# A change to a kernel

A Trainium2 kernel in raw Bass. Each change is traced through the code before it is run; then its result is given, and at the end why.

## The inputs

From the reference program:

~~~python
kernel_name = 'mk_metaformer_d1_conv_nhwc256_r4_1f0901'
~~~

The reference program's inputs, by name, type and shape:

~~~text
x: float32 [1, 128, 32, 64]
L0_conv_protein_pair: float32 [1, 128, 128, 64]
L0_conv_compound_pair: float32 [1, 32, 32, 64]
L0_conv_z_mask: float32 [1, 128, 32, 1]
L0_conv_ln_w: float32 [64]
L0_conv_ln_b: float32 [64]
L0_conv_lnc_w: float32 [32]
L0_conv_lnc_b: float32 [32]
L0_conv_g1_w: float32 [32, 64]
L0_conv_g1_b: float32 [32]
L0_conv_g2_w: float32 [32, 64]
L0_conv_g2_b: float32 [32]
L0_conv_l1_w: float32 [32, 64]
L0_conv_l1_b: float32 [32]
L0_conv_l2_w: float32 [32, 64]
L0_conv_l2_b: float32 [32]
L0_conv_eg_w: float32 [64, 64]
L0_conv_eg_b: float32 [64]
L0_conv_las_w: float32 [64, 32]
L0_conv_las_b: float32 [64]
L0_ffn_W_gat: float32 [64, 16]
L0_ffn_att_src: float32 [4, 4]
L0_ffn_att_dst: float32 [4, 4]
L0_ffn_b_gat: float32 [16]
L0_ffn_ln_gamma: float32 [16]
L0_ffn_ln_beta: float32 [16]
L0_ffn_W1: float32 [4, 64, 128]
L0_ffn_b1: float32 [4, 128]
L0_ffn_W2: float32 [4, 128, 64]
L0_ffn_b2: float32 [4, 64]
L0_ffn_edge_index: int32 [2, 262144]
~~~

## The kernel

This version passes the check below. Parts that the changes do not touch are left out, as marked.

~~~python
from contextlib import ExitStack
from itertools import count
import concourse.bass as bass
from concourse import mybir
from concourse.alu_op_type import AluOpType as ALU
F32 = mybir.dt.float32
BF16 = mybir.dt.bfloat16
I32 = mybir.dt.int32
ACT = mybir.ActivationFunctionType
AX = mybir.AxisListType
P = 128
NC = 32
# ... lines 13 to 16 left out
HEADS, EXPERTS = 4, 4
HF = HEADS * EXPERTS
ROW = HF + 2 * HEADS
HIDDEN = 2 * E
EDGES = 262144
EC = EDGES // P
OWNED = NC * NODES
NONE = -1.0e30
# ... lines 25 to 27 left out
SLOTS = 176
# ... lines 29 to 37 left out
CH3, TAKE3 = 128, 48
NCH3 = EC // CH3
W3 = NCH3 * TAKE3
KEEP3, REST3 = 30, 32
WH = NCH3 * KEEP3 + REST3
SWEEP = 4
SWEEPS = NCH3 // SWEEP
LISTED = SWEEP * KEEP3
# ... lines 46 to 52 left out
OV = 7
OVN = OV * P
# ... lines 55 to 58 left out
CHUNKS = ((0, 24), (24, 32))
XT, CT = NC, NC * NC // P
TILES = XT + CT + P
# ... lines 62 to 64 left out
class Tally:
    def __init__(self, sem):
        self.sem, self.n = sem, 0
    def up(self):
        self.n += 1
        return 1
def build(nc, x, pp, comp, edges, early, biases, late, out, force_general=False):
# ... lines 72 to 74 left out
    def sem(name):
        return ctx.enter_context(nc.semaphore(name))
# ... lines 77 to 148 left out
    clamped = carve(stage_c[:, SLOTS * ROW:6400])(EC)
    c3_ = carve(stage_c[:, SLOTS * ROW:6400])
    agg_in = c3_(NC, ROW)
    fin = c3_(8, NC, HEADS)
# ... lines 153 to 157 left out
    feat_i = sb("feat_i", [P, 2], I32)
# ... lines 159 to 177 left out
    before = sb("before", [P, EXPERTS, EXPERTS])
# ... lines 179 to 194 left out
        part = late_w[:, late_at[0]:late_at[0] + n]
# ... lines 196 to 201 left out
    stats = sb("stats", [P, 5 * TILES])
    tsum, tmean, tssq, tstd, trstd = (stats[:, n * TILES:(n + 1) * TILES] for n in range(5))
# ... lines 204 to 211 left out
    rows = sb("rows", [P, NC, ROW])
    last_row = sb("last_row", [P, ROW])
    number_i, outer_i, middle_i, inner_i = (xnT[:, n, :].bitcast(I32) for n in range(4))
# ... lines 215 to 225 stand in the diff
    rest2 = stage_c[:, FEATS * SENT // 2:FEATS * SENT // 2 + P * (8 - KEEP2)]
    recv = sb("recv", [P, SLOTS + 2])
    local = sb("local", [P, SLOTS])
# ... lines 229 to 231 left out
    dslot = sb("dslot", [P, HEADS, SLOTS])
# ... lines 233 to 238 left out
    e_over, adst_over = edge_room(OV, HEADS), edge_room(OV, HEADS)
    rank_over, key_over, place_over = edge_room(OV), edge_room(OV), edge_room(OV)
    over_i = [edge_room(OV).bitcast(I32) for _ in range(5)]
# ... lines 242 to 249 stand in the diff
    last = sb("last", [P, SLOTT])
    histo = sb("histo", [P, 64])
    same_pair = sb("same_pair", [P, P])
# ... lines 253 to 256 left out
    hid = sb("hid", [P, 2, 4, P])
    hids = [hid, owner_w[:, :, :].rearrange("p a b -> p (a b)").bitcast(F32).rearrange("p (b t n) -> p b t n", b=2, t=4)]
    x_room = xnT[:, :, :].rearrange("p a b -> p (a b)")
# ... lines 260 to 267 stand in the diff
    over_sums = t_room[:, 0:NC * ROW].rearrange("p (j f) -> p j f", j=NC)
    pre = h_room[:, 0:NC * ROW].rearrange("p (j f) -> p j f", j=NC)
    yt = tT[:, :, :, :].rearrange("p b t n -> p b (t n)")
    squares = [squares_a, hid[:, :, :, :].rearrange("p b t n -> p (b t n)")]
    hatt = squares_a.rearrange("p (s j f) -> p s j f", s=2, j=NC)
# ... lines 273 to 279 left out
    over_adst = banks[:, 0:OVN].rearrange("p (t l h) -> p t l h", t=OV, l=NC)
    over_row = banks[0:4, 1024:1024 + OVN]
# ... lines 282 to 285 left out
    per_key_ps = bank[4][:, P:P + 64]
    missing_ps = bank[5][:, 256:257]
    vec, act_, pool_ = sem("vec"), sem("act"), sem("pool")
    x_in, edges_in, comp_in, early_in = sem("x_in"), sem("edges_in"), sem("comp_in"), sem("early_in")
    bias_landed, late_in, weights_scaled = sem("bias_landed"), sem("late_in"), sem("weights_scaled")
    pp_in = [sem(f"pp_in{n}") for n in range(P // GT)]
    consts = sem("consts")
    bias_made, bias_copied = sem("bias_made"), sem("bias_copied")
    diagonals_zero = sem("diagonals_zero")
    summed, centered, squared, sumsq, normed = sem("summed"), sem("centered"), sem("squared"), sem("sumsq"), sem("normed")
    std_x, std_rest, rstd, var2_x, std2_x = sem("std_x"), sem("std_rest"), sem("rstd"), sem("var2_x"), sem("std2_x")
    turned, copied, projected, sigmoided, bank_read = sem("turned"), sem("copied"), sem("projected"), \
        sem("sigmoided"), sem("bank_read")
    scratch_free = sem("scratch_free")
    masked_ab, bdc_ready, blocks_done, nb_centered, nb_squared, nb_sumsq, nb_std, nb_ready = (
        sem(n) for n in ("masked_ab", "bdc_ready", "blocks_done", "nb_centered", "nb_squared", "nb_sumsq", "nb_std",
                         "nb_ready"))
    xn_centered, xn_squared, xn_sumsq, xn_std, xn_ready, gat_done, rows_ready, rows_stored, last_in = (
        sem(n) for n in ("xn_centered", "xn_squared", "xn_sumsq", "xn_std", "xn_ready", "gat_done",
                         "rows_ready", "rows_stored", "last_in"))
    keys_ready, keys_counted, feats_ready, feats_stored, feats_in, shown, keys_taken = (
        sem(n) for n in ("keys_ready", "keys_counted", "feats_ready", "feats_stored", "feats_in", "shown",
                         "keys_taken"))
    recv_sorted, recv_turned, flags_ready, last_copied = (
        sem(n) for n in ("recv_sorted", "recv_turned", "flags_ready", "last_copied"))
    of_node_ready, of_node_turned, of_slot_copied, adst_ready, adst_done, adst_copied = (
        sem(n) for n in ("of_node_ready", "of_node_turned", "of_slot_copied", "adst_ready", "adst_done",
                         "adst_copied"))
    gates_ready, weighed_last, rs_ready, resets_made, resets_copied, room_consts = (
        sem(n) for n in ("gates_ready", "weighed_last", "rs_ready", "resets_made", "resets_copied", "room_consts"))
    sel_ready, over_listed, adst_own_in, over_placed, over_rows_done, over_adst_read, token_copied = (
        sem(n) for n in ("sel_ready", "over_listed", "adst_own_in", "over_placed", "over_rows_done", "over_adst_read",
                         "token_copied"))
    over_scored, over_turned, over_max_ready, over_exp, spread_ready, spread_used, over_copied = (
        sem(n) for n in ("over_scored", "over_turned", "over_max_ready", "over_exp", "spread_ready", "spread_used",
                         "over_copied"))
# ... lines 322 to 328 stand in the diff
    gathered = [sem(f"gathered{n}") for n in range(len(BLOCKS))]
    over_gathered = sem("over_gathered")
    onehots_ready, hist_used, hist_copied, hist_summed, counting_ready = (
        sem(n) for n in ("onehots_ready", "hist_used", "hist_copied", "hist_summed", "counting_ready"))
    hidden_done, gelued, y_done, y_copied = sem("hidden_done"), sem("gelued"), sem("y_done"), sem("y_copied")
    yt_copied, y_turned = sem("yt_copied"), sem("y_turned")
    fin_wanted, fin_done, out_ready, out_stored = sem("fin_wanted"), sem("fin_done"), sem("out_ready"), sem("out_stored")
    gen_out_ready = sem("gen_out_ready")
    groups = [(0, GT), (GT, GT), (XT, CT)] + [(XT + CT + GT * n, GT) for n in range(P // GT)]
    def v3(ap, inner):
        return ap.rearrange("p (a b) -> p a b", b=inner)
# ... lines 340 to 342 left out
    gen_blank, gen_state, gen_edges, gen_idx, gen_score, gen_others, gen_exp, gen_exped, gen_payload = (
        sem(f"gen_{n}") for n in ("blank", "state", "edges", "idx", "score", "others", "exp", "exped", "payload"))
    gen_tick = sem("gen_tick")
    gen_in = [sem(f"gen_in{n}") for n in range(3)]
    gen_same, gen_summed, gen_row, gen_written, gen_mask, gen_steps, gen_back, gen_zero = (
        sem(f"gen_{n}") for n in ("same", "summed", "row", "written", "mask", "steps", "back", "zero"))
# ... lines 349 to 377 left out
    LAST_OF = (7, 11)
    ROWS_AFTER = 0
# ... lines 380 to 386 stand in the diff
    def onehot_of(b, h):
        return onehot[:, b % 2, h] if b < OHB - 1 else onehot_rest[:, h]
# ... lines 389 to 407 left out
    def _(sp):
# ... lines 409 to 451 left out
    def _(pool):
# ... lines 453 to 527 left out
        g.tensor_copy(count_k, count_i[:, :].unsqueeze(2).to_broadcast([P, 64, REP])).then_inc(counting_ready, 1)
        pool.wait_ge(bank_read, NX + NCP + NPR)
        g.memset(adst_block, 0.0).then_inc(room_consts, 1)
        g.iota(number_n, [[1, OVN]], base=0, channel_multiplier=0).then_inc(pool_, t.up())
        g.iota(over_ni[:, :], [[P, OV]], base=0, channel_multiplier=1).then_inc(pool_, t.up())
        g.memset(below[:, :], 1.0).then_inc(pool_, t.up())
# ... lines 534 to 540 stand in the diff
        pool.wait_ge(pool_, t.n)
        pool.sem_inc(room_consts)
        pool.wait_ge(rows_stored, 16)
# ... lines 544 to 557 left out
        with pool.If(pool.value_load(flag[0:1, 0:1], min_val=0, max_val=1) > 0):
# ... lines 559 to 564 left out
            with pool.Fori(0, EC) as step:
                pool.wait_ge(gen_idx, step + 1)
# ... lines 567 to 580 left out
    def _(act):
        a_ = nc.scalar
# ... lines 583 to 615 left out
        a_.activation(dst_next, edst, ACT.Identity, bias=limits[:, 0:1])
        act.wait_ge(sumsq, 2)
        a_.activation(xr[:, 0], tssq[:, 0:XT], ACT.Sqrt, bias=eps[:, 0:1], scale=1.0 / E).then_inc(std_x, 1)
        a_.activation(clamped, esrc, ACT.Sign, bias=limits[:, 1:2]).then_inc(act_, t.up())
# ... lines 620 to 623 left out
        a_.activation(dst_ok, edst, ACT.Sign, bias=limits[:, 2:3], scale=-1.0).then_inc(act_, t.up())
# ... lines 625 to 627 left out
        a_.activation(yscratch, work, ACT.Sign, accum_out=counts[:, 0:1]).then_inc(keys_counted, 1)
# ... lines 629 to 636 left out
        a_.activation(yscratch, clamped, ACT.Sign, accum_out=counts[:, 3:4]).then_inc(keys_counted, 1)
# ... lines 638 to 729 left out
        def exponential(n):
            a, b = span(n)
            act.wait_ge(shifted, n + 1)
            a_.activation(gath[:, a:b, HF:HF + HEADS], e_edge[n % 2][:, 0:4 * (b - a)].rearrange("p (c h) -> p c h", h=HEADS),
                          ACT.Exp).then_inc(exps_done, 1)
# ... lines 735 to 737 left out
        def copy_sums(n):
            act.wait_ge(sums_done, n + 1)
            for o in range(2 if n >= SHARED_FROM else 4):
                a_.activation(block_home(n, o), block_sums(n, o), ACT.Copy).then_inc(sums_copied, 1)
        def copy_over_sums():
            act.wait_ge(spread_used, OV)
            a_.activation(over_sums.rearrange("p (q j) f -> p q (j f)", q=2),
                          banks[:, 0:1024].rearrange("p (q s) -> p q s", q=2)[:, :, 0:NC * ROW // 2], ACT.Copy) \
                .then_inc(over_copied, 1)
        wanted = Tally(fin_wanted)
        def fin_exponential(ap):
            wanted.up()
            act.wait_ge(fin_wanted, wanted.n)
            a_.activation(ap, ap, ACT.Exp).then_inc(fin_done, 1)
        spare = count()
        def load_table(function):
            n = next(spare)
            a_.activation(nstat[:, 5, n:n + 1], eps[:, 0:1], function)
        def weigh(a, b, chunk, e):
            act.wait_ge(gates_ready, chunk + 1)
            for j in range(a, b):
                ins = a_.activation((prods[:, 2, j] if e == 2 else outt[:, j]), yexp[:, e, j, :], ACT.Copy,
                                    scale=fin[:, 3, j, e:e + 1])
            ins.then_inc(weighed_last, 1)
        def chunk_activations(a, b):
            js = slice(a, b)
            fin_exponential(fin[:, 0:2, js])
# ... lines 765 to 770 stand in the diff
        for k in range(PAIRS_F):
            gelu(k)
            if k >= 1:
# ... lines 774 to 780 left out
            if k - 1 in AT_OF_SLOT:
                for g in range(2):
                    copy_of_slot(2 * AT_OF_SLOT.index(k - 1) + g)
            if k - 1 == AT_ADST:
                copy_adst()
            if k - 1 in AT_RESETS:
                copy_resets(AT_RESETS.index(k - 1))
        copy_yt(PAIRS_F - 1)
        copy_y(PAIRS_F - 2)
        copy_y(PAIRS_F - 1)
        load_table(ACT.Exp)
# ... lines 792 to 799 stand in the diff
        exponential(2)
        copy_sums(2)
        fin_exponential(fin[:, 0:3])
        chunk_activations(*CHUNKS[0])
        weigh(*CHUNKS[0], 0, 2)
        exponential(3)
        weigh(*CHUNKS[0], 0, 3)
        copy_sums(3)
        exponential(4)
        copy_sums(4)
        chunk_activations(*CHUNKS[1])
        weigh(*CHUNKS[1], 1, 3)
        act.wait_ge(flag_ready, 1)
        with act.If(act.value_load(flag[0:1, 0:1], min_val=0, max_val=1) > 0):
            with act.Fori(0, EC) as step:
                act.wait_ge(gen_exp, step + 1)
                a_.activation(expo, expo, ACT.Exp).then_inc(gen_exped, 1)
# ... lines 817 to 820 left out
    def _(pe):
        p_ = nc.tensor
# ... lines 823 to 983 left out
        def histogram(b):
            pe.wait_ge(onehots_ready, b + 1)
            high, low = (onehot_of(b, h).rearrange("p k (a c) -> p (k a) c", a=2) for h in range(2))
            pairs = list_width(b) // 2
            for c in range(pairs):
                mm = p_.matmul(pair_ps, high[:, :, c], low[:, :, c], start=(b == 0 and c == 0),
                               stop=(b == OHB - 1 and c == pairs - 1), skip_group_check=True)
            mm.then_inc(hist_used, 1)
# ... lines 992 to 1044 left out
        def turn_scores(n):
            a, b = span(n)
            g, part = rows_of(n)
            pe.wait_ge(scored, n + 1)
            if n == 0:
                pe.wait_ge(adst_copied, 1)
            p_.matmul(score_ps[part, :], e_edge[n % 2][:, 0:4 * (b - a)], ident[:, :], start=True, stop=True,
                      skip_group_check=True).then_inc(scores_turned, 1)
# ... lines 1053 to 1061 left out
        def sum_edges(n):
            a, b = BLOCKS[n]
            pe.wait_ge(payload_ready, n + 1)
            if n == 0:
                pe.wait_ge(over_adst_read, 1)
            elif n == 1:
                pe.wait_ge(over_max_ready, 1)
            elif n == 2:
                pe.wait_ge(over_copied, 1)
            else:
                pe.wait_ge(sums_copied, 4 * 2)
            for j in range(a, b):
                mm = p_.matmul(bank[SUM_BANKS[n][(j - a) // 4]][:, 4 * ROW * ((j - a) % 4):4 * ROW * ((j - a) % 4) + 4 * ROW],
                               of_node[:, P * j:P * j + P], gath[:, 4 * j:4 * j + 4, :].rearrange("p c f -> p (c f)"),
                               start=True, stop=True)
            mm.then_inc(sums_done, 1)
        def turn_over_scores():
            pe.wait_ge(over_scored, 1)
            pe.wait_ge(token_copied, 1)
            for n in range(OV):
                mm = p_.matmul(over_row[:, P * n:P * n + P], e_over[:, n, :], ident[:, :], start=True, stop=True)
            mm.then_inc(over_turned, 1)
        def turn_over_maxima():
            pe.wait_ge(over_max_ready, 1)
            for which, source in enumerate((over_max, over_lm)):
                for n in range(OV):
                    mm = p_.matmul(over_back[which][:, n, :], source[:, P * n:P * n + P], ident[0:4, 0:4], start=True, stop=True)
            mm.then_inc(over_turned, 1)
        def sum_over():
            pe.wait_ge(sums_copied, 4)
            for n in range(OV):
                pe.wait_ge(spread_ready, n + 1)
                for q in range(2):
                    mm = p_.matmul(bank[q][:, 0:NC * ROW // 2], over_part[:, n].rearrange("p o l -> p (o l)"),
                                   spread[n % len(spread)][:, 16 * q:16 * q + 16, :].rearrange("p j f -> p (j f)"),
                                   start=(n == 0), stop=(n == OV - 1), skip_group_check=True)
                mm.then_inc(spread_used, 1)
        pe.wait_ge(bank_read, NX + NCP + NPR + NLAS)
        hidden(0)
        for k in range(PAIRS_F):
# ... lines 1102 to 1110 left out
            if k in AT_OF_SLOT:
                for g in range(2):
                    turn_of_node(2 * AT_OF_SLOT.index(k) + g)
            if k == AT_SELECT:
                list_over()
            if k == AT_ADST:
# ... lines 1117 to 1145 stand in the diff
        p_.matmul(missing_ps, ones_col[:, :], counts[:, 4:5], start=False, stop=True).then_inc(missing_summed, 1)
        sum_edges(2)
        turn_scores(3)
        turn_maxima(3)
        sum_edges(3)
        turn_scores(4)
        turn_maxima(4)
        sum_edges(4)
        pe.wait_ge(flag_ready, 1)
        with pe.If(pe.value_load(flag[0:1, 0:1], min_val=0, max_val=1) > 0):
            pe.wait_ge(gen_blank, 1)
            with pe.Fori(0, EC) as step:
                pe.wait_ge(gen_idx, step + 1)
                p_.matmul(bank[0][:, 0:P], dst1.to_broadcast([P, P]), ident[:, :], start=True, stop=True).then_inc(gen_same, 1)
                pe.wait_ge(gen_score, step + 1)
# ... lines 1161 to 1164 left out
                pe.wait_ge(gen_payload, step + 1)
                p_.matmul(bank[2][:, 0:HEADS + HF], same, payload, start=True, stop=True).then_inc(gen_summed, 1)
    @block.vector
    def _(dve):
        v = nc.vector
        t = Tally(vec)
# ... lines 1171 to 1184 left out
        def settle():
            dve.wait_ge(vec, t.n)
        dve.wait_ge(numbers, 2)
        v.tensor_single_scalar(feat_i[:, 1:2], feat_i[:, 0:1], FEATS - 1, ALU.bitwise_and).then_inc(vec, t.up())
        for part, by, mask_ in ((outer_i, 5, 3), (middle_i, 3, 3), (inner_i, 0, 3), (low_number, 2, 1)):
# ... lines 1190 to 1193 left out
        for part, digit, middle in ((outer_f, outer_i, -2.0), (middle_f, middle_i, -2.0)):
# ... lines 1195 to 1197 left out
        for n, (number, op, factor) in enumerate(((0.0, ALU.is_equal, -1.0), (1.0, ALU.is_equal, 2.0), (2.0, ALU.is_equal, 2.0),
                                                  (3.0, ALU.is_equal, 2.0), (4.0, ALU.is_equal, -1.0), (4.5, ALU.is_ge, 1.0))):
# ... lines 1200 to 1202 left out
        for part, square_ in ((outer_f, square_f), (middle_f, square_2), (inner_f, square_3)):
# ... lines 1204 to 1216 left out
        def compact(source, dest, width, chunks, take, first=None, between=None, rounds=None):
            for r in rounds or range(take // 8):
                for c in range(chunks):
                    if r:
                        dve.wait_ge(vec, t.n - chunks + 1)
                    v.max(dest[:, take * c + 8 * r:take * c + 8 * r + 8], source[:, width * c:width * (c + 1)]) \
                        .then_inc(vec, t.up())
                if between is not None:
                    between(2 * r)
                if r == 0 and first is not None:
                    first()
                if r < take // 8 - 1:
                    for c in range(chunks):
                        dve.wait_ge(vec, t.n - chunks + 1)
                        part = source[:, width * c:width * (c + 1)]
                        v.match_replace(part, dest[:, take * c + 8 * r:take * c + 8 * r + 8], part, 0.0) \
                            .then_inc(vec, t.up())
                    if between is not None:
                        between(2 * r + 1)
            settle()
# ... lines 1237 to 1349 left out
        for r in range(REST1 // 8):
            eight = sent[:, NCH1 * KEEP1 + 8 * r:NCH1 * KEEP1 + 8 * r + 8]
# ... lines 1352 to 1366 left out
        for part, by, mask_ in ((outer, 15, 3), (middle, 13, 3), (low_i, 12, 1), (top_i, 5, 0x1F000)):
            v.tensor_scalar(part, keyi[:, 0], by, mask_, ALU.arith_shift_right, ALU.bitwise_and).then_inc(vec, t.up())
        for part, bits in ((mid_i, 0xF00), (bottom_i, 0xFF)):
            v.tensor_single_scalar(part, keyi[:, 0], bits, ALU.bitwise_and).then_inc(vec, t.up())
        settle()
        for part, digit, centre in ((outer_at, outer, -2.0), (middle_at, middle, -2.0)):
# ... lines 1373 to 1378 left out
        for n, part in enumerate((outer_at, middle_at, inner_at)):
            v.tensor_scalar(feats[:, 1 + n], part, PENALTY, None, ALU.mult).then_inc(vec, t.up())
        v.scalar_tensor_tensor(far, outer_at, PENALTY, outer_at, ALU.mult, ALU.mult).then_inc(vec, t.up())
        for part in (middle_at, inner_at):
# ... lines 1383 to 1422 left out
        def update(m):
# ... lines 1424 to 1427 left out
            js = slice(8 * m, 8 * m + 8)
# ... lines 1429 to 1431 left out
            v.tensor_tensor(xin[:, js, :], xin[:, js, :], sig[:, js, 0:E], ALU.add).then_inc(vec, t.up())
        def token_center():
            settle()
            v.tensor_reduce(nstat[:, 0], xin[:, :, :], AX.X, ALU.add).then_inc(vec, t.up())
# ... lines 1436 to 1438 left out
        def token_squares(b):
            dve.wait_ge(xn_squared, b + 1)
            ins = v.tensor_reduce(nstat[:, 1, 16 * b:16 * b + 16], v3(squares[b], E), AX.X, ALU.add)
# ... lines 1442 to 1450 left out
        def node_row_parts():
            dve.wait_ge(gat_done, 1)
            v.tensor_copy(rows[:, :, 0:HF], v3(bank[6][:, :], HF)).then_inc(vec, t.up())
            settle()
            for n in range(2):
                v.tensor_tensor(hatt[:, n], rows[:, :, 0:HF], att[:, n, :].unsqueeze(1).to_broadcast([P, NC, HF]), ALU.mult) \
                    .then_inc(vec, t.up())
# ... lines 1458 to 1469 stand in the diff
                compound_diagonals()
            elif m == AT_SUM:
# ... lines 1472 to 1478 left out
            elif m in AT_UPDATE:
                update(AT_UPDATE.index(m))
            elif m == AT_TOKENS:
                token_center()
            elif m in AT_TOKEN_SQUARES:
                token_squares(AT_TOKEN_SQUARES.index(m))
# ... lines 1485 to 1488 left out
        per_row = v3(coll, 8)
        v.tensor_copy(v3(rest2, 8 - KEEP2), per_row[:, :, KEEP2:8]).then_inc(vec, t.up())
        v.tensor_copy(v3(cand2[:, 0:P * KEEP2], KEEP2), per_row[:, :, 0:KEEP2]).then_inc(vec, t.up())
        settle()
        for r in range(REST2 // 8):
            eight = cand2[:, P * KEEP2 + 8 * r:P * KEEP2 + 8 * r + 8]
            v.max(eight, rest2).then_inc(vec, t.up())
# ... lines 1496 to 1530 left out
        v.tensor_tensor(excess[:, 1:2], recv[:, SLOTS:SLOTS + 1], excess[:, 0:1], ALU.add).then_inc(vec, t.up())
        v.tensor_scalar(over_sel, iota_n, recv[:, SLOTS:SLOTS + 1], None, ALU.is_ge).then_inc(vec, t.up())
        settle()
        v.scalar_tensor_tensor(over_sel, iota_n, excess[:, 1:2], over_sel, ALU.is_lt, ALU.mult).then_inc(sel_ready, 1)
        v.memset(rs[:, 0, 0:1], NONE).then_inc(vec, t.up())
        v.tensor_scalar(rs[:, 0, 1:SLOTT], last[:, 0:SLOTT - 1], NONE, None, ALU.mult).then_inc(vec, t.up())
        v.tensor_scalar(rs[:, 1, :], last[:, :], NONE, None, ALU.mult).then_inc(vec, t.up())
        settle()
        v.engine_nop().then_inc(rs_ready, 1)
        v.tensor_scalar(counts[:, 5:6], excess[:, 1:2], float(OVN), None, ALU.min).then_inc(vec, t.up())
        v.tensor_scalar(excess[:, 2:3], recv[:, SLOTS:SLOTS + 1], float(OVN), None, ALU.min).then_inc(vec, t.up())
        v.tensor_scalar(counts[:, 1:2], counts[:, 1:2], float(SLOTT), None, ALU.min).then_inc(vec, t.up())
        settle()
        v.tensor_tensor(counts[:, 5:6], counts[:, 5:6], excess[:, 2:3], ALU.subtract).then_inc(vec, t.up())
        v.tensor_tensor(counts[:, 2:3], counts[:, 0:1], counts[:, 1:2], ALU.subtract).then_inc(vec, t.up())
# ... lines 1546 to 1549 left out
        v.tensor_tensor(counts[:, 2:3], counts[:, 2:3], counts[:, 5:6], ALU.subtract).then_inc(vec, t.up())
        def over_choice():
            chosen = work[:, 0:OV * MORE].rearrange("p (t k) -> p t k", t=OV)
            owner_i, ph_i, jj_i, key_i, pl_i = over_i
            dve.wait_ge(over_listed, 1)
            v.tensor_tensor(rank_over, over_n[:, :], over_keys[:, :, MORE], ALU.subtract).then_inc(vec, t.up())
            v.tensor_copy(owner_i, over_keys[:, :, MORE + 1]).then_inc(vec, t.up())
            settle()
# ... lines 1558 to 1564 stand in the diff
            v.tensor_reduce(key_over, chosen, AX.X, ALU.add).then_inc(vec, t.up())
            settle()
            v.tensor_scalar(key_i, key_over, -1.0, None, ALU.add).then_inc(vec, t.up())
            settle()
# ... lines 1569 to 1590 stand in the diff
            settle()
            v.tensor_single_scalar(cdigit[:, 0:n], cidx[:, 0:n], 6, ALU.arith_shift_right).then_inc(vec, t.up())
            v.tensor_single_scalar(cdigit[:, n:2 * n], cidx[:, 0:n], 63, ALU.bitwise_and).then_inc(vec, t.up())
            settle()
            v.tensor_scalar(digit16[:, 0:2 * n], cdigit[:, 0:2 * n], float(FIRST_K), None, ALU.add).then_inc(vec, t.up())
            settle()
# ... lines 1597 to 1606 stand in the diff
                settle()
                if r < REST3 // 8 - 1:
                    v.match_replace(rest, eight, rest, 0.0).then_inc(vec, t.up())
                    settle()
            digits(rest_top, SWEEPS, REST3)
        def onehots(b):
            if b >= 2:
                dve.wait_ge(hist_used, b - 1)
            n, whole = list_width(b), digit_ps.bitcast(BF16)
            for h in range(2):
                at = 2 * LISTED * (b // 2) + (LISTED * h + OHC * (b % 2) if b < OHB - 1 else REST3 * h)
                every_k = whole[:, at:at + n].rearrange("p (a c) -> p a c", a=2).unsqueeze(1)
                ins = v.tensor_tensor(onehot_of(b, h).rearrange("p k (a c) -> p k a c", a=2),
                                      every_k.to_broadcast([P, 64, 2, n // 2]),
                                      count_k[:, :, 0:n // 2].unsqueeze(2).to_broadcast([P, 64, 2, n // 2]), ALU.is_equal)
            ins.then_inc(onehots_ready, 1)
        def edges_scores(n):
            a, b = span(n)
            e = e_edge[n % 2][:, 0:4 * (b - a)]
            dve.wait_ge(gathered[n], 16 * (b - a))
            if n == 0:
                dve.wait_ge(adst_copied, 1)
            v.tensor_tensor(e.rearrange("p (c h) -> p c h", h=HEADS), gath[:, a:b, HF:HF + HEADS], adst_edge[:, a:b, :],
                            ALU.add).then_inc(vec, t.up())
            settle()
            v.scalar_tensor_tensor(e, e, 0.2, e, ALU.mult, ALU.max).then_inc(scored, 1)
        def edges_maxima(n):
            g, part = rows_of(n)
            dve.wait_ge(scores_turned, n + 1)
            if n == 0:
                dve.wait_ge(resets_copied, 2)
            v.tensor_tensor_scan(fwd_max[part, :], resets[part, g, 0, :], score_ps[part, :], NONE, ALU.add, ALU.max) \
                .then_inc(vec, t.up())
            settle()
            v.tensor_tensor_scan(seg_max[n % 2][part, ::-1], resets[part, g, 1, ::-1], fwd_max[part, ::-1], NONE, ALU.add,
                                 ALU.max).then_inc(max_ready, 1)
        def edges_payload(n):
            a, b = span(n)
            e = e_edge[n % 2][:, 0:4 * (b - a)]
            top_ = max_ps[:, 0:4 * (b - a)]
            dve.wait_ge(max_turned, n + 1)
            v.tensor_tensor(e, e, top_, ALU.subtract).then_inc(shifted, 1)
            if n == 0:
                dve.wait_ge(last_copied, 1)
            v.tensor_tensor(gath[:, a:b, HF + HEADS:ROW], top_.rearrange("p (c h) -> p c h", h=HEADS),
                            wide(last_t[:, a:b], HEADS), ALU.mult).then_inc(vec, t.up())
            settle()
            dve.wait_ge(exps_done, n + 1)
            msg = gath[:, a:b, 0:HF].rearrange("p l (h e) -> p l h e", h=HEADS)
            v.tensor_tensor(msg, msg, gath[:, a:b, HF:HF + HEADS].unsqueeze(3).to_broadcast([P, b - a, HEADS, EXPERTS]),
                            ALU.mult).then_inc(payload_ready, 1)
# ... lines 1658 to 1661 left out
        def over_places():
            dve.wait_ge(over_placed, 1)
            v.tensor_tensor(over_part, over_l[:, :, :].unsqueeze(2).to_broadcast([P, OV, 4, NC]),
                            over_h[:, :, :].unsqueeze(3).to_broadcast([P, OV, 4, NC]), ALU.mult).then_inc(vec, t.up())
            dve.wait_ge(over_rows_done, 1)
            room = over_tmp.rearrange("p (t l h) -> p t l h", t=OV, l=NC)
            v.tensor_tensor(room, over_adst, over_l[:, :, :].unsqueeze(3).to_broadcast([P, OV, NC, HEADS]), ALU.mult) \
                .then_inc(over_adst_read, 1)
# ... lines 1670 to 1683 stand in the diff
            v.tensor_tensor(e_over, gath[:, SLOTT:SLOTT + OV, HF:HF + HEADS], adst_over, ALU.add).then_inc(vec, t.up())
            settle()
            v.scalar_tensor_tensor(e_over, e_over, 0.2, e_over, ALU.mult, ALU.max).then_inc(over_scored, 1)
        def over_maxima():
            dve.wait_ge(over_turned, 1)
            v.tensor_tensor_scan(over_fwd, fwd_reset, over_row, NONE, ALU.add, ALU.max).then_inc(vec, t.up())
            settle()
            v.tensor_tensor_scan(over_max[:, ::-1], rev_reset[:, ::-1], over_fwd[:, ::-1], NONE, ALU.add, ALU.max) \
                .then_inc(vec, t.up())
            settle()
            v.scalar_tensor_tensor(over_lm, rev_reset, -1.0, over_max, ALU.is_lt, ALU.mult).then_inc(over_max_ready, 1)
        def over_payload():
            dve.wait_ge(over_turned, 2)
            v.tensor_tensor(e_over, e_over, over_back[0], ALU.subtract).then_inc(over_scored, 1)
# ... lines 1698 to 1702 left out
        def over_spread():
            settle()
            for n in range(OV):
                if n >= len(spread):
                    dve.wait_ge(spread_used, n - len(spread) + 1)
                v.tensor_tensor(spread[n % len(spread)], wide(over_j[:, n, :], ROW),
                                gath[:, SLOTT + n, :].unsqueeze(1).to_broadcast([P, NC, ROW]), ALU.mult) \
                    .then_inc(spread_ready, 1)
        def hist_counts():
            dve.wait_ge(hist_used, OHB)
            v.tensor_scalar(histo[:, :], pair_ps[:, 0:P:2], odd[:, 0:1], None, ALU.mult).then_inc(vec, t.up())
            settle()
            v.scalar_tensor_tensor(histo[:, :], pair_ps[:, 1:P:2], odd[:, 1:2], histo[:, :], ALU.mult, ALU.add) \
                .then_inc(hist_copied, 1)
            dve.wait_ge(hist_copied, 1)
            v.tensor_reduce(nstat[:, 0, 0:1], histo[:, :], AX.X, ALU.add).then_inc(vec, t.up())
            settle()
            v.tensor_scalar(counts[:, 4:5], nstat[:, 0, 0:1], -1.0, None, ALU.mult).then_inc(missing_ready, 1)
# ... lines 1721 to 1765 left out
        def chunk_gates(a, b):
            js, m = slice(a, b), b - a
            whole, part, both = agg_in[:, js, :], pre[:, js, :], fin[:, 0:2, js]
            def per_head(n):
                return fin[:, n, js].unsqueeze(3).to_broadcast([P, m, HEADS, EXPERTS])
            def every_token(n):
                return gat_aff[:, n, :].unsqueeze(1).to_broadcast([P, m, HF])
            settle()
            v.tensor_scalar(fin[:, 0, js], whole[:, :, HF:HF + HEADS], 0.5, NONE, ALU.is_lt, ALU.mult).then_inc(vec, t.up())
            settle()
            v.tensor_tensor(fin[:, 0, js], fin[:, 0, js], whole[:, :, HF + HEADS:ROW], ALU.add).then_inc(vec, t.up())
            settle()
            v.tensor_tensor(fin[:, 2, js], fin[:, 0, js], part[:, :, HF + HEADS:ROW], ALU.max).then_inc(vec, t.up())
            settle()
            v.tensor_tensor(fin[:, 0, js], fin[:, 0, js], fin[:, 2, js], ALU.subtract).then_inc(vec, t.up())
            v.tensor_tensor(fin[:, 1, js], part[:, :, HF + HEADS:ROW], fin[:, 2, js], ALU.subtract).then_inc(vec, t.up())
            settle()
            v.engine_nop().then_inc(fin_wanted, want.up())
            dve.wait_ge(fin_done, want.n)
            v.tensor_tensor(fin[:, 4, js], whole[:, :, HF:HF + HEADS], fin[:, 0, js], ALU.mult).then_inc(vec, t.up())
            v.tensor_tensor(fin[:, 5, js], part[:, :, HF:HF + HEADS], fin[:, 1, js], ALU.mult).then_inc(vec, t.up())
            v.tensor_tensor(heads(hatt[:, 0, js]), heads(whole[:, :, 0:HF]), per_head(0), ALU.mult).then_inc(vec, t.up())
            v.tensor_tensor(heads(hatt[:, 1, js]), heads(part[:, :, 0:HF]), per_head(1), ALU.mult).then_inc(vec, t.up())
            dve.wait_ge(vec, t.n - 2)
            v.scalar_tensor_tensor(fin[:, 5, js], fin[:, 5, js], 1e-16, fin[:, 4, js], ALU.add, ALU.add).then_inc(vec, t.up())
            settle()
            v.reciprocal(fin[:, 6, js], fin[:, 5, js]).then_inc(vec, t.up())
            agg, other_ = hatt[:, 0, js], hatt[:, 1, js]
            v.tensor_tensor(agg, agg, other_, ALU.add).then_inc(vec, t.up())
            settle()
            v.tensor_tensor(heads(agg), heads(agg), per_head(6), ALU.mult).then_inc(vec, t.up())
            settle()
            v.tensor_tensor(agg, agg, every_token(0), ALU.add).then_inc(vec, t.up())
            settle()
            v.tensor_reduce(nstat[:, 0, js], agg, AX.X, ALU.add).then_inc(vec, t.up())
# ... lines 1801 to 1813 stand in the diff
            score, top, gate, sel = fin[:, 2, js], nstat[:, 0, js], fin[:, 3, js], fin[:, 5, js]
            v.tensor_tensor(score, fin[:, 1, js], wide(nstat[:, 3, js], EXPERTS), ALU.mult).then_inc(vec, t.up())
# ... lines 1816 to 1821 left out
            larger, equal = heads(agg), heads(other_)
            v.tensor_reduce(top, score, AX.X, ALU.max).then_inc(vec, t.up())
# ... lines 1824 to 1826 left out
            v.tensor_tensor(gate, score, wide(top, EXPERTS), ALU.subtract).then_inc(fin_wanted, want.up())
# ... lines 1828 to 1833 left out
            v.tensor_reduce(fin[:, 4, js], larger, AX.X, ALU.add).then_inc(vec, t.up())
            settle()
            v.tensor_scalar(sel, fin[:, 4, js], 1.5, None, ALU.is_lt).then_inc(vec, t.up())
            settle()
            dve.wait_ge(fin_done, want.n)
            v.tensor_tensor(gate, gate, sel, ALU.mult).then_inc(vec, t.up())
            settle()
            v.tensor_reduce(nstat[:, 1, js], gate, AX.X, ALU.add).then_inc(vec, t.up())
            settle()
            v.reciprocal(nstat[:, 3, js], nstat[:, 1, js]).then_inc(vec, t.up())
            settle()
            v.tensor_tensor(gate, gate, wide(nstat[:, 3, js], EXPERTS), ALU.mult).then_inc(gates_ready, gated.up())
            dve.wait_ge(gates_ready, gated.n)
        def product(a, b, e):
            js = slice(a, b)
            v.tensor_tensor(prods[:, e, js, :], yexp[:, e, js, :], wide(fin[:, 3, js, e], E), ALU.mult).then_inc(vec, t.up())
# ... lines 1850 to 1855 left out
        def add_weighed(a, b, parts, ready):
            settle()
            dve.wait_ge(weighed_last, parts)
            v.tensor_tensor(outt[:, a:b], outt[:, a:b], prods[:, 2, a:b], ALU.add).then_inc(vec, t.up())
            settle()
# ... lines 1861 to 1904 stand in the diff
        dve.wait_ge(last_in, 16)
        settle()
        own_part()
# ... lines 1908 to 1926 stand in the diff
        chunk_gates(*CHUNKS[1])
        for e in range(3):
            product(*CHUNKS[1], e)
        add_products(*CHUNKS[1])
        add_input(*CHUNKS[1])
        add_weighed(*CHUNKS[1], 3, out_ready)
        with dve.If(dve.value_load(flag[0:1, 0:1], min_val=0, max_val=1) > 0):
            n0 = Tally(gen_steps)
            dve.wait_ge(out_stored, 16 * len(CHUNKS))
# ... lines 1936 to 1943 left out
            v.memset(agg_in[:, :, HF + HEADS:ROW], NONE).then_inc(gen_blank, 1)
            dve.wait_ge(gen_edges, 32)
            v.tensor_scalar(gen_plain, gen_src, float(LAST), None, ALU.min).then_inc(gen_steps, n0.up())
            dve.wait_ge(gen_steps, n0.n)
            v.scalar_tensor_tensor(gen_keys, gen_dst, float(NODES), gen_plain, ALU.mult, ALU.add) \
                .then_inc(gen_steps, n0.up())
            dve.wait_ge(gen_steps, n0.n)
            v.tensor_scalar(gen_plain, gen_dst, float(NODES), None, ALU.is_lt).then_inc(gen_steps, n0.up())
# ... lines 1952 to 2065 left out
~~~

## The check

Each version is built for the chip and then run in the instruction-level simulator with its race detector on. The run must end, and the outputs must be finite and agree with the reference within bounds. A version can fail by a data race, a semaphore race, a deadlock, NaN or inf, wrong values, a read of memory that it has not written, or a refusal by the build. The simulator fills memory that was never written with NaN and refuses most reads of bytes that still belong to an earlier tile.

## Change 1, to the kernel above

~~~diff
--- before.py
+++ after.py
@@ -215,11 +215,11 @@
     outer_f, middle_f, inner_f, square_f, square_2, square_3, pf = (xnT[:, n, :] for n in range(4, 11))
     low_number = xnT[:, 11, :].bitcast(I32)
     work = xn[:, :, :].rearrange("p j e -> p (j e)")
-    ccand = stats[:, 0:W3]
     cidx, cdigit = work[:, 0:LISTED].bitcast(I32), work[:, 128:128 + 2 * LISTED].bitcast(I32)
     digit16 = work[:, 384:384 + LISTED].bitcast(BF16)
     rest, rest_top = work[:, 3 * WH:3 * WH + NCH3 * (TAKE3 - KEEP3)], work[:, 512:512 + REST3]
     cand1 = sb("cand1", [P, W1])
+    taken = [part[:, SWEEP * TAKE3 * n:SWEEP * TAKE3 * (n + 1)] for part in (cand1, stats) for n in range(2)]
     sent = sb("sent", [P, SENT])
     senti = sb("senti", [P, 3, SLOTS], I32)
     cand2 = sb("cand2", [P, W2])
@@ -242,8 +242,8 @@
     token_over = edge_room(OV)
     excess = edge_room(3)
     row_i, turned_i, idx = (senti[:, n] for n in range(3))
-    e_edge = [cand1[:, 128 * n:128 * n + 128] for n in range(2)]
-    fwd_max = cand1[:, 256:384]
+    e_edge = [stats[:, 384 + 128 * n:384 + 128 * n + 128] for n in range(2)]
+    fwd_max = stats[:, 640:768]
     seg_max = [cand2[:, 128 * n:128 * n + 128] for n in range(2)]
     rs = sent[:, 0:P].bitcast(BF16).rearrange("p (s q) -> p s q", s=2)
     adst_block = psig[:, :, :, :].rearrange("p a b c -> p (a b c)").rearrange("p (j o h) -> p j o h", j=NC, o=4)
@@ -260,8 +260,9 @@
     h_room = hid[:, :, :, :].rearrange("p b t n -> p (b t n)")
     w_room = owner_w[:, :, :].rearrange("p a b -> p (a b)").bitcast(F32)
     t_room = tT[:, :, :, :].rearrange("p b t n -> p (b t n)")
-    fwd_reset, over_tmp, over_fwd = x_room[0:4, 0:OVN], x_room[:, 1024:1024 + OVN], x_room[0:4, 1024:1024 + OVN]
-    rev_reset, token_row, over_lm = h_room[0:4, 0:OVN], w_room[0:4, 0:OVN], w_room[0:4, 0:OVN]
+    token_step, over_tmp, over_fwd = x_room[0:4, 0:OVN + 1], x_room[:, 1024:1024 + OVN], x_room[0:4, 1024:1024 + OVN]
+    fwd_reset, rev_reset = token_step[:, 0:OVN], token_step[:, 1:OVN + 1]
+    token_row, over_lm = w_room[0:4, 0:OVN], w_room[0:4, 0:OVN]
     over_max = t_room[0:4, 0:OVN]
     spread = [room[:, 0:NC * ROW].rearrange("p (j f) -> p j f", j=NC)
               for room in (x_room, x_room[:, 1024:2048], t_room, h_room, w_room)]
@@ -322,7 +323,7 @@
     scored, scores_turned, max_ready, max_turned, shifted, exps_done, payload_ready, sums_done, sums_read, sums_copied = (
         sem(n) for n in ("scored", "scores_turned", "max_ready", "max_turned", "shifted", "exps_done", "payload_ready",
                          "sums_done", "sums_read", "sums_copied"))
-    clamped_parts = sem("clamped_parts")
+    clamped_parts, swept = sem("clamped_parts"), sem("swept")
     numbers, row_weights, owners_ready = sem("numbers"), sem("row_weights"), sem("owners_ready")
     missing_ready, missing_summed, flag_ready, idx_ready = (
         sem(n) for n in ("missing_ready", "missing_summed", "flag_ready", "idx_ready"))
@@ -380,7 +381,10 @@
     AT_RECV, AT_FLAGS, AT_SELECT, AT_ADST, AT_RESETS = 2, 5, 7, 10, (11, 12)
     AT_OF_SLOT = (6, 7, 8, 9)
     ADST_SPREAD = 3
-    HISTOGRAM_AT = (12, 14)
+    HISTOGRAM_AT = {9: (0, 1), 12: (2,), 13: (3,)}
+    SWEEP_OPS = 4 + 8 * (TAKE3 // 8 - 1)
+    SWEPT_AT = {4: 3, 5: 6, 6: 4, 7: 4, 8: 2, 11: 3, 12: 2, 13: 2, 14: 2, 15: 2, 16: 2, 17: 2, 18: 2, 34: 5, 36: 8, 38: 2,
+                58: 2, 59: 2, 60: 2, 61: 2}
     TURNED_TO = (7, 5)
     def list_width(b):
         return OHC if b < OHB - 1 else REST3
@@ -534,7 +538,7 @@
         pool.wait_ge(pool_, t.n)
         g.tensor_copy(iota_n, number_n).then_inc(pool_, t.up())
         g.tensor_copy(over_n[:, :], over_ni[:, :]).then_inc(pool_, t.up())
-        g.tensor_copy(recv[:, SLOTS + 1:SLOTS + 2], feat_i[:, 0:1]).then_inc(pool_, t.up())
+        g.tensor_scalar(recv[:, SLOTS + 1:SLOTS + 2], feat_i[:, 0:1], float(-P), None, ALU.add).then_inc(pool_, t.up())
         g.tensor_copy(ident_h[:, :, :], wide(ident[:, :], HEADS)).then_inc(pool_, t.up())
         g.affine_select(out=below[:, :], in_=below[:, :], compare_op=ALU.is_gt, fill=0.0, base=0, pattern=[[1, P]],
                         channel_multiplier=-1).then_inc(pool_, t.up())
@@ -765,6 +769,9 @@
             load_table(ACT.Sqrt)
             wanted.up()
             act.wait_ge(fin_wanted, wanted.n)
+            a_.activation(hatt[:, 1, js], hatt[:, 0, js], ACT.Square).then_inc(fin_done, 1)
+            wanted.up()
+            act.wait_ge(fin_wanted, wanted.n)
             a_.activation(nstat[:, 2, js], nstat[:, 1, js], ACT.Sqrt, bias=eps[:, 1:2], scale=1.0 / HF).then_inc(fin_done, 1)
             load_table(ACT.Exp)
             fin_exponential(fin[:, 3, js])
@@ -792,8 +799,8 @@
         act.wait_ge(over_rows_done, 2)
         a_.activation(token_row, over_row, ACT.Copy).then_inc(token_copied, 1)
         exponential(0)
+        exponential(1)
         copy_sums(0)
-        exponential(1)
         over_exponential()
         copy_sums(1)
         copy_over_sums()
@@ -1117,29 +1124,27 @@
                 edge_adst()
             if k in AT_RESETS:
                 spread_resets(AT_RESETS.index(k))
-            if k in HISTOGRAM_AT:
-                histogram(HISTOGRAM_AT.index(k))
+            for b in HISTOGRAM_AT.get(k, ()):
+                histogram(b)
         turn_back(PAIRS_F - 1)
         over_rows()
         turn_scores(0)
-        histogram(2)
+        histogram(4)
         turn_maxima(0)
-        histogram(3)
+        histogram(5)
+        turn_over_scores()
+        turn_scores(1)
+        histogram(6)
         sum_edges(0)
-        histogram(4)
-        turn_scores(1)
-        histogram(5)
+        turn_over_maxima()
         turn_maxima(1)
-        turn_over_scores()
-        histogram(6)
-        turn_over_maxima()
-        sum_edges(1)
         histogram(7)
         histogram(8)
-        sum_over()
-        turn_scores(2)
+        sum_edges(1)
         pe.wait_ge(hist_copied, 1)
         p_.matmul(per_key_ps, same_pair[:, :], histo[:, :], start=True, stop=True).then_inc(hist_summed, 1)
+        turn_scores(2)
+        sum_over()
         turn_maxima(2)
         pe.wait_ge(missing_ready, 1)
         p_.matmul(missing_ps, ones_col[:, :], counts[:, 2:3], start=True, stop=False)
@@ -1458,12 +1463,27 @@
             settle()
             v.tensor_reduce(rows[:, :, HF:ROW].rearrange("p j (s h) -> p s j h", s=2),
                             hatt.rearrange("p s j (h e) -> p s j h e", h=HEADS), AX.X, ALU.add).then_inc(rows_ready, 1)
+        sweeping = Tally(swept)
+        def sweep_ops(number):
+            for _ in range(number):
+                n = sweeping.n
+                g, i = divmod(n, SWEEP_OPS)
+                step, c = divmod(i, SWEEP)
+                part = clamped[:, CH3 * (SWEEP * g + c):CH3 * (SWEEP * g + c + 1)]
+                eight = taken[g][:, TAKE3 * c + 8 * (step // 2):TAKE3 * c + 8 * (step // 2) + 8]
+                if step:
+                    dve.wait_ge(swept, n - SWEEP + 1)
+                if step % 2 == 0:
+                    v.max(eight, part).then_inc(swept, sweeping.up())
+                else:
+                    v.match_replace(part, eight, part, 0.0).then_inc(swept, sweeping.up())
         for m in range(SHOWS):
             dve.wait_ge(shown, m + 1)
             for r in range(RPG):
                 k = RPG * m + r
                 v.max(coll[:, 8 * k:8 * k + 8], bank[4 + m % 2][:, SENT * r:SENT * (r + 1)]) \
                     .then_inc(*((vec, t.up()) if r < RPG - 1 else (keys_taken, 1)))
+            sweep_ops(SWEPT_AT.get(m, 0))
             if protein_at(m):
                 read_bank(EARLY + m - PROTEINS_FROM)
             if m == 1:
@@ -1558,7 +1578,7 @@
             v.tensor_tensor(chosen, iota_k[:, :].unsqueeze(1).to_broadcast([P, OV, MORE]), wide(rank_over, MORE),
                             ALU.is_equal).then_inc(vec, t.up())
             v.tensor_single_scalar(ph_i, owner_i, 3, ALU.bitwise_and).then_inc(vec, t.up())
-            v.tensor_single_scalar(jj_i, owner_i, 2, ALU.arith_shift_right).then_inc(vec, t.up())
+            v.tensor_scalar(jj_i, owner_i, 2, NC - 1, ALU.arith_shift_right, ALU.bitwise_and).then_inc(vec, t.up())
             settle()
             v.tensor_tensor(chosen, chosen, over_keys[:, :, 0:MORE], ALU.mult).then_inc(vec, t.up())
             settle()
@@ -1569,22 +1589,16 @@
             v.tensor_single_scalar(idx[:, SLOTT:SLOTT + OV], key_i, NODES - 1, ALU.bitwise_and).then_inc(idx_ready, 1)
             v.tensor_single_scalar(pl_i, key_i, 12, ALU.arith_shift_right).then_inc(vec, t.up())
             settle()
-            v.scalar_tensor_tensor(token_over, owner_i, float(NC), pl_i, ALU.mult, ALU.add).then_inc(vec, t.up())
+            v.scalar_tensor_tensor(token_over, owner_i, float(NC), pl_i, ALU.mult, ALU.subtract).then_inc(vec, t.up())
             every = iota_j.unsqueeze(1).to_broadcast([P, OV, NC])
             v.tensor_tensor(over_l[:, :, :], every, wide(pl_i, NC), ALU.is_equal).then_inc(vec, t.up())
             v.tensor_tensor(over_j[:, :, :], every, wide(jj_i, NC), ALU.is_equal).then_inc(vec, t.up())
             v.tensor_tensor(over_h[:, :, :], iota_k[:, 0:4].unsqueeze(1).to_broadcast([P, OV, 4]), wide(ph_i, 4),
                             ALU.is_equal).then_inc(vec, t.up())
             settle()
-            v.engine_nop().then_inc(over_placed, 1)
-        def between_sweeps(n):
-            if n == 2:
-                over_choice()
-        chunks = v3(ccand, TAKE3)
-        sweep_width = SWEEP * CH3
+            v.tensor_scalar(token_over, token_over, -NONE, None, ALU.mult).then_inc(over_placed, 1)
         def sweep(g):
-            compact(clamped[:, sweep_width * g:sweep_width * (g + 1)], ccand[:, SWEEP * TAKE3 * g:SWEEP * TAKE3 * (g + 1)],
-                    CH3, SWEEP, TAKE3, between=between_sweeps if g == 0 else None)
+            sweep_ops(SWEEP_OPS * (g + 1) - sweeping.n)
         def digits(values, g, n):
             v.tensor_scalar(cidx[:, 0:n] if g == SWEEPS else v3(cidx[:, 0:n], KEEP3), values, -1.0, None, ALU.add) \
                 .then_inc(vec, t.up())
@@ -1597,10 +1611,11 @@
             v.tensor_copy(digit_ps[:, LISTED * g:LISTED * g + n], digit16[:, 0:2 * n].bitcast(F32)).then_inc(vec, t.up())
             settle()
         def sweep_digits(g):
-            digits(chunks[:, SWEEP * g:SWEEP * (g + 1), 0:KEEP3], g, LISTED)
+            dve.wait_ge(swept, SWEEP_OPS * (g + 1))
+            found = v3(taken[g], TAKE3)
+            v.tensor_copy(v3(rest, TAKE3 - KEEP3)[:, SWEEP * g:SWEEP * (g + 1)], found[:, :, KEEP3:TAKE3]).then_inc(vec, t.up())
+            digits(found[:, :, 0:KEEP3], g, LISTED)
         def rest_digits():
-            v.tensor_copy(v3(rest, TAKE3 - KEEP3), chunks[:, :, KEEP3:TAKE3]).then_inc(vec, t.up())
-            settle()
             for r in range(REST3 // 8):
                 eight = rest_top[:, 8 * r:8 * r + 8]
                 v.max(eight, rest).then_inc(vec, t.up())
@@ -1670,14 +1685,10 @@
             dve.wait_ge(over_adst_read, 1)
             v.tensor_reduce(adst_over, room.rearrange("p t l h -> p t h l"), AX.X, ALU.add).then_inc(vec, t.up())
             dve.wait_ge(token_copied, 1)
-            v.memset(fwd_reset[:, 0:1], NONE).then_inc(vec, t.up())
-            v.memset(rev_reset[:, OVN - 1:OVN], NONE).then_inc(vec, t.up())
-            v.tensor_tensor(fwd_reset[:, 1:OVN], token_row[:, 1:OVN], token_row[:, 0:OVN - 1], ALU.not_equal) \
+            v.memset(token_step[:, 0:1], NONE).then_inc(vec, t.up())
+            v.memset(token_step[:, OVN:OVN + 1], NONE).then_inc(vec, t.up())
+            v.tensor_tensor(token_step[:, 1:OVN], token_row[:, 0:OVN - 1], token_row[:, 1:OVN], ALU.subtract) \
                 .then_inc(vec, t.up())
-            settle()
-            v.tensor_scalar(rev_reset[:, 0:OVN - 1], fwd_reset[:, 1:OVN], NONE, None, ALU.mult).then_inc(vec, t.up())
-            settle()
-            v.tensor_scalar(fwd_reset[:, 1:OVN], fwd_reset[:, 1:OVN], NONE, None, ALU.mult).then_inc(vec, t.up())
         def over_scores():
             dve.wait_ge(over_gathered, 16 * OV)
             settle()
@@ -1801,13 +1812,13 @@
             settle()
             v.scalar_tensor_tensor(agg, wide(nstat[:, 0, js], HF), -1.0 / HF, agg, ALU.mult, ALU.add).then_inc(vec, t.up())
             settle()
-            v.tensor_tensor(other_, agg, agg, ALU.mult).then_inc(vec, t.up())
-            settle()
+            v.engine_nop().then_inc(fin_wanted, want.up())
+            v.tensor_tensor(whole[:, :, 0:HF], agg, every_token(1), ALU.mult).then_inc(vec, t.up())
+            settle()
+            v.tensor_reduce(fin[:, 1, js], whole[:, :, 0:HF].rearrange("p j (h e) -> p j e h", h=HEADS), AX.X, ALU.add) \
+                .then_inc(vec, t.up())
+            dve.wait_ge(fin_done, want.n)
             v.tensor_reduce(nstat[:, 1, js], other_, AX.X, ALU.add).then_inc(fin_wanted, want.up())
-            dve.wait_ge(fin_wanted, want.n)
-            v.tensor_tensor(other_, agg, every_token(1), ALU.mult).then_inc(vec, t.up())
-            settle()
-            v.tensor_reduce(fin[:, 1, js], other_.rearrange("p j (h e) -> p j e h", h=HEADS), AX.X, ALU.add).then_inc(vec, t.up())
             dve.wait_ge(fin_done, want.n)
             v.reciprocal(nstat[:, 3, js], nstat[:, 2, js]).then_inc(vec, t.up())
             settle()
@@ -1861,44 +1872,45 @@
             v.tensor_tensor(outt[:, a:b], outt[:, a:b], prods[:, 0, a:b], ALU.add).then_inc(ready, 1)
         want, gated = Tally(fin_wanted), Tally(gates_ready)
         dve.wait_ge(normed, len(groups))
+        dve.wait_ge(counting_ready, 1)
         sweep(0)
         sweep_digits(0)
-        dve.wait_ge(counting_ready, 1)
+        over_choice()
         onehots(0)
         onehots(1)
         sweep(1)
         sweep_digits(1)
-        edges_scores(0)
         onehots(2)
-        edges_maxima(0)
         onehots(3)
-        edges_payload(0)
-        over_places()
         sweep(2)
         sweep_digits(2)
+        sweep(3)
+        edges_scores(0)
+        sweep_digits(3)
+        rest_digits()
         onehots(4)
-        edges_scores(1)
         onehots(5)
-        edges_maxima(1)
-        sweep(3)
-        edges_payload(1)
-        sweep_digits(3)
+        edges_maxima(0)
+        over_places()
         over_scores()
         onehots(6)
+        edges_payload(0)
+        edges_scores(1)
+        onehots(7)
         over_maxima()
-        onehots(7)
+        edges_maxima(1)
+        onehots(8)
+        edges_payload(1)
         over_payload()
-        rest_digits()
-        onehots(8)
-        over_spread()
         dve.wait_ge(late_in, 16)
         v.tensor_scalar(gat_aff[:, 1], gat_aff[:, 1], 1.0 / HEADS, None, ALU.mult).then_inc(vec, t.up())
         v.tensor_reduce(beta_mean[:, :], gat_aff[:, 2].rearrange("p (h e) -> p e h", h=HEADS), AX.X, ALU.add) \
             .then_inc(vec, t.up())
         settle()
         v.tensor_scalar(beta_mean[:, :], beta_mean[:, :], 1.0 / HEADS, None, ALU.mult).then_inc(vec, t.up())
+        hist_counts()
+        over_spread()
         edges_scores(2)
-        hist_counts()
         edges_maxima(2)
         hist_keys()
         edges_payload(2)
@@ -1908,19 +1920,19 @@
         own_sums()
         dve.wait_ge(sums_copied, 12)
         dve.wait_ge(y_copied, PAIRS_F)
+        edges_scores(3)
         chunk_gates(*CHUNKS[0])
         product(*CHUNKS[0], 0)
-        edges_scores(3)
+        edges_maxima(3)
         product(*CHUNKS[0], 1)
-        edges_maxima(3)
+        edges_payload(3)
         add_products(*CHUNKS[0])
-        edges_payload(3)
         add_input(*CHUNKS[0])
-        add_weighed(*CHUNKS[0], 2, out_ready)
         edges_scores(4)
         edges_sums(3)
         edges_maxima(4)
         edges_payload(4)
+        add_weighed(*CHUNKS[0], 2, out_ready)
         edges_sums(4)
         dve.wait_ge(sums_copied, 16)
         dve.wait_ge(sums_read, 4)
~~~

### Trace

1. Hunks in order.
- `ccand` goes. `taken` gives four 192-column lists, two in `cand1` and two in `stats`.
- `e_edge` moves to `stats` 384:640 and `fwd_max` to `stats` 640:768.
- `fwd_reset` and `rev_reset` become shifted views of `token_step`, OVN+1 = 897 columns of `x_room`.
- Semaphore `swept` is added. `HISTOGRAM_AT` becomes a dict, and `SWEEP_OPS` and `SWEPT_AT` are new.
- Pool: the last `recv` column becomes the number minus P.
- ACT: a Square into `hatt[:, 1]` is added, and `exponential(1)` goes ahead of `copy_sums(0)`.
- PE: the tail is reordered (histograms, over scores and maxima, `turn_scores(2)`, `sum_over`).
- DVE: `sweep_ops` runs inside the SHOWS loop. `over_choice` masks `jj_i`, subtracts `pl_i` and scales `token_over`.
- DVE: `sweep` and `sweep_digits` use `swept`, and the resets are built by one subtract.
- DVE: `chunk_gates` takes its squares from ACT. The main sequence of DVE calls is reordered.

2. Do the new views fit?
NCH3 = 2048/128 = 16 and SWEEPS = 4. Each `taken` list is 4*48 = 192 columns, so `cand1` is used to 384, where `fwd_max` used to end. `stats` has 5*168 = 840 columns. Lists 2 and 3 use 0:384, `e_edge` 384:640 and `fwd_max` 640:768. They are disjoint and inside the tensor.

3. Is the sweep chain ordered?
`SWEEP_OPS` = 4 + 8*5 = 44.
- Op n=0..3: step 0, no wait, a max on chunks 0..3.
- Op 4: step 1, a `match_replace` on chunk 0. It waits for `swept` >= 4-4+1 = 1, which is op 0.
- Op 43: step 10, c=3. It waits for 40, which is op 39, the replace of the same chunk. It writes columns 40:48 of the list.
- Op 44: g=1, step 0, on new bytes.

The Trainium skill warns that a same-engine read after write is unsafe without a semaphore. Here each dependence has one. `SWEPT_AT` sums to 19+17+15+8 = 59, so sweep 0 and 15 operations of sweep 1 run in the loop, all of them in `cand1`. `sweep(1)` then issues 88-59 = 29. Whether ACT's last read of `clamped` is ordered before m=4 depends partly on omitted lines, so it stays unproved.

4. `sweep_digits(g)` waits for 44*(g+1), then copies `[P,4,18]` to `rest`, work columns 1536 and up. `digits` writes 0:120, 128:368 and 384:504. These do not overlap, and its settles cover the copy before `rest_digits`. `over_choice` writes `work[:, 0:OV*MORE]` after that settle. MORE is not printed.

5. Do the resets still mean what they did?
`fwd_reset[i] = token[i-1]-token[i]` is zero for equal tokens and, if the tokens ascend, at most -1e30 otherwise. `rev_reset[i]` is `token_step[i+1]`, the same boundary seen from the left. The masks and the minus sign fit a recv number offset by -128, with `pl_i` subtracted. The omitted encoding of the owner keeps the ascending order from being fully checked. The edge memsets at 0 and 896 touch columns that the subtract, 1:896, does not.

6. Gates: `want.up()` by `engine_nop` follows a settle on `agg`. ACT squares `hatt[:, 0, js]` into `hatt[:, 1, js]` and increments `fin_done`. DVE meanwhile writes `whole`, whose values have already been consumed. It waits for `fin_done` before reading `other_`, and increments `fin_wanted` on that reduce. ACT's two `wanted.up()` calls pair with these two, so the counts agree.

7. PE and DVE through the loop.
- k=9 needs `onehots_ready` 2. DVE reaches `onehots(1)` after `over_choice`, which needs the listing made at k=7.
- `histogram(2)` at k=12 needs `onehots(2)`, whose wait is `hist_used` >= 1, given at k=9.
- `histogram(3)` at k=13 needs `onehots(3)`, which waits for 2.

No cycle appears. The bank of `pair_ps` is not printed, so a `start=True` by `edge_adst` in the same bank is left open.

8. Tail, first part.
- `turn_scores(0)` needs `scored` 1, which DVE gives without `histogram(4)`.
- `onehots(4)` waits for 3 and `onehots(5)` for 4; both counts come from the loop.
- `turn_maxima(0)` needs `edges_maxima(0)`, after `onehots(5)`: given.
- `turn_over_scores` needs `over_scores`, which stands ahead of `onehots(6)`.
- `turn_scores(1)` needs `scored` 2, after `edges_payload(0)`, whose exponential ACT runs first.
- `histogram(6)`, `sum_edges(0)` and `turn_over_maxima` need `onehots(6)`, the payload and `over_maxima`. `onehots(7)` waits for `hist_used` 6, from `histogram(5)`.
- `turn_maxima(1)` follows `edges_maxima(1)`. `onehots(8)` waits for 7, from `histogram(6)`.

ACT's `exponential(1)` ahead of `copy_sums(0)` waits only for `shifted` 2, which needs `turn_maxima(1)`. That matmul does not wait for `copy_sums(0)`, so this part runs.

9. Tail, second part. PE now issues `sum_edges(1)`, `pe.wait_ge(hist_copied, 1)`, the per-key matmul, `turn_scores(2)`, `sum_over()`. DVE issues `hist_counts()`, `over_spread()`, `edges_scores(2)`. `hist_counts` waits for `hist_used` OHB and then increments `hist_copied`, so the per-key matmul proceeds. The question is whether `over_spread` can finish before `sum_over` starts.

`spread` lists five rooms and `OV = 7`. In `over_spread`:
- n=0..4: no wait; `spread_ready` reaches 5.
- n=5: `if n >= len(spread)` holds, so `dve.wait_ge(spread_used, 5 - 5 + 1)`, that is `spread_used` >= 1.

The only printed increment of `spread_used` is `mm.then_inc(spread_used, 1)` in `sum_over`. On PE that stands behind `turn_scores(2)`, which begins with `pe.wait_ge(scored, n + 1)`, that is `scored` >= 3.

10. Can `scored` reach 3 some other way? It is incremented once per `edges_scores`, and `over_scores` uses `over_scored`. At this point blocks 0 and 1 have given 2. The third comes from `edges_scores(2)`, which follows `over_spread()` in DVE's stream. DVE waits for PE's `sum_over`, and PE waits for DVE's `edges_scores(2)`. ACT cannot break this: `copy_over_sums` waits for `spread_used` 7 and `exponential(2)` for `shifted` 3. The removed order had `sum_over()` before `turn_scores(2)`, which let n=5 and n=6 go on. The cycle does not depend on timing.

11. The remaining order: in `CHUNKS[0]`, `add_weighed` now follows `edges_payload(4)`. ACT runs its first `weigh` calls before and after `exponential(3)`, so no further cycle appears there, and it lies beyond the stop anyway.

12. Weighing: the open points (the `pair_ps` bank, ACT's last use of `clamped`, the token order) are only possible and rest on omitted lines. The cycle between `over_spread` at n=5 and `turn_scores(2)` is certain on every schedule from the printed lines. The forecast is that the run will stop with PE waiting for `scored` 3 and DVE waiting for `spread_used` 1.

Verdict before the run: it deadlocks (chance of passing: 3 in 100).

### Result

The version deadlocked.

~~~text
DeadlockException: Deadlock detected!
simulate(): machine quiescent with 32 timeline(s) still parked — deadlock:
  core 0 I-1111: parked on SemWait { wait: SyncWait { sync_type: semaphore, id: 190, ant_name: Some("spread_used"), wait_mode: sem_ge_imm, wait_value: Some(7), wait_reg: None }, receive_overhead_ns: 8 }
  core 0 I-2604: parked on SemWait { wait: SyncWait { sync_type: semaphore, id: 192, ant_name: Some("scored"), wait_mode: sem_ge_imm, wait_value: Some(3), wait_reg: None }, receive_overhead_ns: 29 }
[cut]
~~~

## Trying a fix

Steps 9 and 10 found this. `scored` 3 is PE's wait in `turn_scores(2)`; `spread_used` 7 is ACT's in `copy_over_sums`; DVE's wait for 1 is in the cut part. `sum_over()` must precede `turn_scores(2)` on PE; that keeps DVE's new order.

~~~diff
--- before.py
+++ after.py
@@ -1144,6 +1144,6 @@
         pe.wait_ge(hist_copied, 1)
         p_.matmul(per_key_ps, same_pair[:, :], histo[:, :], start=True, stop=True).then_inc(hist_summed, 1)
+        sum_over()
         turn_scores(2)
-        sum_over()
         turn_maxima(2)
         pe.wait_ge(missing_ready, 1)
~~~

`sum_over` needs `sums_copied` 4, given by `copy_sums(0)`, and `spread_ready`, whose first five counts need nothing from PE. Its increments release n=5 and n=6, then `edges_scores(2)` gives `scored` 3. `hist_copied` comes before `over_spread`, so the per-key matmul may stay ahead. No count or space changes. The remaining risk is a fault hidden behind the stop: the bank of `pair_ps`, the token order, or ACT's last use of `clamped`. Chance of passing: 83 in 100.

The patched version passed the check.

The run confirms the cycle is gone and that no second fault stops the check; it was not run on a chip. The patch cures, giving up only `turn_scores(2)` ahead of `sum_over()`. "must precede" is too strong: `edges_scores(2)` ahead of `over_spread()` on DVE also breaks the cycle, untested. "need nothing from PE" is false: `hist_counts()`, ahead of `over_spread()`, waits for PE's `hist_used`; only the first five trips have no wait of their own.

## Why change 1 failed

The rule comes from the code: an engine's later increments cannot meet a wait ahead of them in its own stream. The starting kernel had the same waits in `over_spread()` and also ran it before `edges_scores(2)` on DVE, but its PE ran `sum_over()` before `turn_scores(2)`. A chip would hang too (not run): no increment could ever arrive, and the Trainium skill's "Debugging Trainium Hangs" lists unsatisfiable semaphore waits as a cause.

The trace in hindsight. The trace's forecast was right, and steps 9 and 10 decided it.

Step 3 is false in "It writes columns 40:48 of the list": for op 43, c = 3, so the columns are 48*3+40 = 184 to 192 of the list. This leaves the verdict untouched.

The doubts about ACT's last use of `clamped`, the bank of `pair_ps`, the token order and MORE rested on omitted lines. The patched version keeps all those lines, so none fails the check there. For the chip that settles nothing.

To carry over. When calls are reordered on one engine's stream, take each ring of buffers with fewer slots than trips (here five rooms for seven) and check that each release which the ring loop waits for stands ahead of any wait whose increment the filling engine gives only after the ring loop.
